# A change to a kernel

A Trainium2 kernel in raw Bass. Each change is traced through the code before it is run; then its result is given, and at the end why.

## The inputs

The reference program's inputs, by name, type and shape:

~~~text
L0_attn_h: float32 [2, 2048, 256]
L0_attn_gamma: float32 [256]
L0_attn_beta: float32 [256]
L0_attn_Wq: float32 [256, 1024]
L0_attn_bq: float32 [1024]
L0_attn_Wk: float32 [256, 1024]
L0_attn_bk: float32 [1024]
L0_attn_Wv: float32 [256, 1024]
L0_attn_bv: float32 [1024]
L0_attn_Wo: float32 [1024, 256]
L0_attn_bo: float32 [256]
L0_ffn_w_gate: int32 [768, 256]
L0_ffn_w_up: int32 [768, 256]
L0_ffn_w_down: int32 [256, 768]
~~~

## The kernel

This version passes the check below. Parts that the changes do not touch are left out, as marked.

~~~python
from contextlib import ExitStack
import concourse.bass as bass
from concourse import mybir
ALU = mybir.AluOpType
ACT = mybir.ActivationFunctionType
AX = mybir.AxisListType
F32 = mybir.dt.float32
F32R = mybir.dt.float32r
BF16 = mybir.dt.bfloat16
I32 = mybir.dt.int32
P = 128
BATCH, SEQ, DM = 2, 2048, 256
HEADS, DK = 16, 64
HID = 768
PAIRS = HEADS // 2
TT = SEQ // P
KC = DM // P
MC = HID // P
QKV = 3 * P
TG = 4
GROUPS = TT // TG
OC = HEADS * DK // P
SCALE = DK ** -0.5
DEQ = 1.0 / 127.0
EPS = 1e-5
MASKED = -1e30
ROWS = 2 * TT
COUPLES = ROWS // 2
def postln_block_kernel(nc, h, gamma, beta, wqkv, bqkv, wo, bo, wgate_t, wup_t, wdown_t,
                        cos, sin, ident, ident2, mask, attn, out):
    with ExitStack() as ctx:
        def sb(name, shape, dt):
            return ctx.enter_context(nc.sbuf_tensor(name, shape, dt))
        def sem(name):
            return ctx.enter_context(nc.semaphore(name))
# ... lines 36 to 53 left out
        with ExitStack() as ctx_attn:
            def sba(name, shape, dt):
                return ctx_attn.enter_context(nc.sbuf_tensor(name, shape, dt))
# ... lines 57 to 75 left out
        def split_sb(name, n):
            t = sb(name, [P, 2, n], F32R)
            return [t[:, 0, :], t[:, 1, :]]
# ... lines 79 to 97 left out
        with ExitStack() as ctx_ps:
            s_ps = ctx_ps.enter_context(nc.psum_tensor("s_ps", [P, 4, 512], F32))
            t_ps = ctx_ps.enter_context(nc.psum_tensor("t_ps", [P, 3, 512], F32))
            o_ps = ctx_ps.enter_context(nc.psum_tensor("o_ps", [P, 512], F32))
        s_bank = [s_ps[:, i, :] for i in range(4)]
        gu_ps = ctx.enter_context(nc.psum_tensor("gu_ps", [P, 4, 512], F32))
        y_ps = ctx.enter_context(nc.psum_tensor("y_ps", [P, TG * DM], F32))[:, :]
        z_ps = ctx.enter_context(nc.psum_tensor("z_ps", [P, TG * DM], F32))[:, :]
# ... lines 106 to 118 left out
        a_hi = sem("a_hi")
        a_lo = sem("a_lo")
        w_in = sem("w_in")
        w_hi = sem("w_hi")
        w_lo = sem("w_lo")
        qkv_done = sem("qkv_done")
        qkv_copied = sem("qkv_copied")
        v_hi = sem("v_hi")
        v_lo = sem("v_lo")
        biased = sem("biased")
        rope_mul = sem("rope_mul")
        roped = sem("roped")
        b_scaled = sem("b_scaled")
        b_in = [sem(f"b_in{i}") for i in range(2)]
        qk_turned = sem("qk_turned")
        qk_hi_done = sem("qk_hi_done")
        qk_lo_done = sem("qk_lo_done")
        scored = sem("scored")
        max_part = sem("max_part")
# ... lines 138 to 142 left out
        pv_done = sem("pv_done")
        o_out = sem("o_out")
        o_turned = sem("o_turned")
        r_sum = sem("r_sum")
# ... lines 147 to 171 left out
        x_lo = sem("x_lo")
        gate_up = sem("gate_up")
        silu_done = sem("silu_done")
        hid_done = sem("hid_done")
        hid_hi = sem("hid_hi")
        hid_lo = sem("hid_lo")
        z_done = sem("z_done")
        tile_done = sem("tile_done")
        out_stored = sem("out_stored")
        MUL, TURN_QK, EXP, TURN, PV, FIN = 4, 2, -1, -2, -4, -6
        order = [(0, t) for t in range(TT)] + [(1, t) for t in range(TT)]
        def row(j):
            return order[j % ROWS]
        def row_units(j):
            return [(j, u) for u in range(row(j)[1] // 4 + 1)]
        def width(x):
            return min(4, row(x[0])[1] + 1 - 4 * x[1])
        NU = sum(len(row_units(j)) for j in range(ROWS))
        assert NU % 4 == 0
        def units_to(j):
            return NU * (j // ROWS) + sum(len(row_units(a)) for a in range(j % ROWS + 1))
        def unit_no(x):
            return units_to(x[0] - 1) + x[1]
        NPART = sum(len(row_units(j)) for j in range(ROWS) if len(row_units(j)) > 1)
        def parts_to(j):
            return NPART * (j // ROWS) + sum(len(row_units(a)) for a in range(j % ROWS + 1)
                                             if len(row_units(a)) > 1)
        class Steps:
            def __init__(self, kind):
                self.rows = range(0 if kind == "first" else -ROWS, ROWS if kind == "last" else 2 * ROWS)
                self.steps = range(-MUL if kind == "first" else 0, ROWS - FIN if kind == "last" else ROWS)
            def tile(self, i, stage):
                return [i + stage] if i + stage in self.rows else []
            def units(self, i, stage):
                return row_units(i + stage) if i + stage in self.rows else []
            def couple(self, i, stage):
                return [(i + stage) // 2] if i + stage in self.rows else []
            def final(self, i):
                return self.couple(i, FIN) if i % 2 == 0 else []
        WEIGHTS_A, WEIGHTS_B, BIAS_A, BIAS_B = TT - 2, 2 * TT - 4, TT + 4, 4
        FIRST, MIDDLE, LAST = Steps("first"), Steps("middle"), Steps("last")
        ring = []
        for i in range(ROWS):
            tr = [("turn",) + x for x in MIDDLE.units(i, TURN)]
            ring += tr[0:1] + [("out", 2 * c, 0) for c in MIDDLE.final(i)] + [("mul", i + MUL, 0)]
            ring += tr[1:2] + [("qk", i + TURN_QK, 0)] + tr[2:4]
        while len(ring) % 3:
            ring.append(None)
        slots = {x: n for n, x in enumerate(ring) if x}
        ring_step = {"turn": -TURN, "out": -FIN, "mul": -MUL, "qk": -TURN_QK}
        def slot(x):
            kind, j, u = x
            pairs = (j + ring_step[kind]) // ROWS
            return slots[(kind, j - pairs * ROWS, u)] + pairs * len(ring)
        def bank(kind, j, u=0):
            return t_ps[:, slot((kind, j, u)) % 3, :]
        def use_before(seq, x):
            n = slot(x) - 3
            while True:
                pairs, y = n // len(ring), ring[n % len(ring)]
                if y is not None:
                    y = (y[0], y[1] + pairs * ROWS, y[2])
                    if y[1] in seq.rows:
                        return y
                    if y[1] + ring_step[y[0]] < seq.steps[0]:
                        return None
                n -= 3
        block = ctx.enter_context(nc.Block())
        @block.sync
        def _(sp):
            for dst, src in ((cos_sb[:, :, :], cos), (sin_sb[:, :, :], sin), (id_f[:, :], ident),
                             (id_2[:, :], ident2), (id_b[:, :], mask[0]), (mask_b[:, :], mask[1]),
                             (gam[:, :], gamma),
                             (bet[:, :], beta)):
                sp.dma_start(dst, src).then_inc(const_in, 16)
            sp.wait_ge(primed, 1)
            with sp.Fori(0, BATCH) as b:
# ... lines 249 to 251 left out
                def load_w(cols):
                    for j in range(3):
                        sp.dma_start(w_raw[:, :, j, :],
                                     wqkv[j, :, bass.ds(cols, P)].rearrange("(k p) n -> p k n", p=P))\
                          .then_inc(w_in, 16)
                def load_b(head, cols):
                    here = slice(head * DK, (head + 1) * DK)
                    for j in range(3):
                        sp.dma_start(b_qkv[:, j, here],
                                     bqkv[j, bass.ds(cols, DK)].partition_broadcast(P)).then_inc(b_in[head], 16)
                load_w(0)
                load_b(0, 0)
                load_b(1, DK)
                def pair(pr, last):
                    it = b * PAIRS + pr
                    split = sp.snap(it * 4 + 4)
                    biases_used = [sp.snap(it * ROWS + TT), sp.snap(it * ROWS + 2 * TT)]
                    divided = [sp.snap(it * COUPLES + COUPLES // 2), sp.snap(it * COUPLES + COUPLES)]
                    cols = [sp.snap(pr * P), sp.snap(pr * P + DK)]
                    next_cols = [sp.snap(pr * P + P), sp.snap(pr * P + (P + DK))]
                    all_stored = sp.snap(b * (16 * PAIRS) + (16 * PAIRS + 16))
                    all_projected = sp.snap(it * ROWS + ROWS)
                    if not last:
                        sp.wait_ge(w_lo, split)
                        load_w(next_cols[0])
                    for head in range(2):
                        if not last:
                            sp.wait_ge(biased, biases_used[head])
                            load_b(head, next_cols[head])
                        elif head == 1:
                            sp.wait_ge(qkv_done, all_projected)
                            for dst, src, k in ((wo_raw, wo, OC), (wg_raw, wgate_t, KC), (wu_raw, wup_t, KC),
                                                (wd_raw, wdown_t, MC)):
                                if dst is wd_raw:
                                    sp.wait_ge(o_stored[0], all_stored)
                                sp.dma_start(dst.rearrange("p (k n) -> p k n", k=k),
                                             src.rearrange("(k p) n -> p k n", p=P)).then_inc(cw_in, 16)
                        sp.wait_ge(normed, divided[head])
                        sp.dma_start(attn[bass.ds(b, 1), :, bass.ds(cols[head], DK)]
# ... lines 291 to 297 left out
                sp.dma_start(bo_sb[:, :], bo.partition_broadcast(P)).then_inc(bo_in, 16)
                def load_o(rows):
                    sp.dma_start(o_all, attn[bass.ds(b, 1), bass.ds(rows, TG * P), :]
                                 .rearrange("a (t p) n -> p (a t) n", p=P)).then_inc(o_in, 16)
                def load_h(rows):
                    sp.dma_start(h_g.rearrange("p (t d) -> p t d", t=TG),
                                 h[bass.ds(b, 1), bass.ds(rows, TG * P), :]
                                 .rearrange("a (t p) d -> p (a t) d", p=P)).then_inc(hg_in, 16)
                def store_out(rows):
                    sp.dma_start(out[bass.ds(b, 1), bass.ds(rows, TG * P), :]
                                 .rearrange("a (t p) d -> p (a t) d", p=P),
                                 out_g.rearrange("p (t d) -> p t d", t=TG)).then_inc(out_stored, 16)
                load_o(0)
                load_h(0)
                with sp.Fori(0, GROUPS - 1) as g:
                    c = b * GROUPS + g
                    turned_o, added, done = sp.snap(c * OC + OC), sp.snap(c + 1), sp.snap(c + 2)
                    rows, next_rows = sp.snap(g * (TG * P)), sp.snap(g * (TG * P) + TG * P)
                    sp.wait_ge(c_turned, turned_o)
                    load_o(next_rows)
                    sp.wait_ge(x_added, added)
                    load_h(next_rows)
                    sp.wait_ge(tile_done, done)
                    store_out(rows)
                last_done = sp.snap(b * GROUPS + GROUPS + 1)
                sp.wait_ge(tile_done, last_done)
                store_out((GROUPS - 1) * TG * P)
            sp.wait_ge(out_stored, 16 * BATCH * GROUPS + 16)
            for head in range(2):
                sp.wait_ge(o_stored[head], 16 * BATCH * PAIRS + 16)
        @block.gpsimd
        def _(pool):
            pool.wait_ge(const_in, 16 * 8)
            def tile(n, head, t):
                x = qkv_f[t % 4]
                here = slice(head * DK, (head + 1) * DK)
                pool.wait_ge(qkv_copied, n + 1)
                nc.gpsimd.tensor_tensor(x[:, :, :], x[:, :, :], b_qkv[:, :, here], ALU.add).then_inc(biased, 1)
                pool.wait_ge(biased, n + 1)
                pool.wait_ge(roped, 2 * n + 8)
                x4 = x[:, 0:2, :].rearrange("p v (a d) -> p (v a) d", a=2)
                nc.gpsimd.tensor_tensor(rope_s[:, :, :].rearrange("p v (a d) -> p (v a) d", a=2), x4,
                                        sin_sb[:, t, :].unsqueeze(1).broadcast_to([P, 4, DK // 2]),
                                        ALU.mult).then_inc(rope_mul, 1)
                pool.wait_ge(rope_mul, 2 * n + 1)
                nc.gpsimd.tensor_tensor(x4, x4, cos_sb[:, t, :].unsqueeze(1).broadcast_to([P, 4, DK // 2]),
                                        ALU.mult).then_inc(rope_mul, 1)
                pool.wait_ge(rope_mul, 2 * n + 2)
                pool.wait_ge(qk_turned, n + 1)
                half = DK // 2
                for a, op in ((0, ALU.subtract), (1, ALU.add)):
                    c = x[:, 0:2, a * half:(a + 1) * half].unsqueeze(2).broadcast_to([P, 2, 2, half])
                    s = rope_s[:, :, (1 - a) * half:(2 - a) * half].unsqueeze(2).broadcast_to([P, 2, 2, half])
                    nc.gpsimd.tensor_tensor(rope_d[t % 2][:, :, :, a * half:(a + 1) * half], c, s, op)\
                      .then_inc(roped, 1)
                pool.wait_ge(v_hi, n + 1)
                nc.gpsimd.tensor_tensor(v_st[:, t, head, 1, :], x[:, 2, :], v_st[:, t, head, 0, :].bitcast(F32),
                                        ALU.subtract).then_inc(v_lo, 1)
            with pool.Fori(0, BATCH * PAIRS) as it:
                for j in range(ROWS):
                    head, t = row(j)
                    if t == 0:
                        pool.wait_ge(b_scaled, it * 2 + (head + 1))
                    tile(it * ROWS + j, head, t)
        @block.scalar
        def _(act):
            act.wait_ge(const_in, 16 * 8)
            act.wait_ge(primed, 1)
            with act.Fori(0, BATCH) as b:
                act.wait_ge(out_stored, b * (16 * GROUPS) + 16)
                act.wait_ge(a_eps, b + 1)
                nc.scalar.activation(std[:, :], mv[:, :, 1], ACT.Sqrt).then_inc(a_std, 1)
                for i in range(KC * GROUPS):
# ... lines 371 to 376 left out
                    act.wait_ge(a_affine, b * 8 + (i + 1))
                    nc.scalar.activation(hn[:, 0, k, 512 * g:512 * (g + 1)], hn_f[i % 2], ACT.Copy)\
                      .then_inc(a_hi, 1)
                def weights(n, head):
                    act.wait_ge(w_in, n * 48 + 48)
                    wh = w_hl[:, 0, :, :].rearrange("p k (j n) -> p k j n", j=3)
                    here = slice(head * DK, (head + 1) * DK)
                    nc.scalar.activation(wh[:, :, 0, here], w_raw[:, :, 0, here], ACT.Copy, scale=SCALE)\
                      .then_inc(w_hi, 1)
                    nc.scalar.activation(wh[:, :, 1:3, here], w_raw[:, :, 1:3, here], ACT.Copy).then_inc(w_hi, 1)
                def bias(n, head):
                    act.wait_ge(b_in[head], n * 48 + 48)
                    here = slice(head * DK, (head + 1) * DK)
                    nc.scalar.activation(b_qkv[:, 0, here], b_qkv[:, 0, here], ACT.Copy, scale=SCALE)\
                      .then_inc(b_scaled, 1)
                def run(seq, it):
                    def copy_qkv(j):
                        n = it * ROWS + j
                        act.wait_ge(qkv_done, n + 1)
                        act.wait_ge(v_lo, n + 1)
                        act.wait_ge(roped, n * 2 + 2)
                        nc.scalar.activation(qkv_f[j % 4][:, :, :], bank("mul", j)[:, 0:3 * DK]
                                             .rearrange("p (j d) -> p j d", j=3), ACT.Copy).then_inc(qkv_copied, 1)
                    def copy_v(j):
                        head, t = row(j)
                        act.wait_ge(biased, it * ROWS + (j + 1))
                        nc.scalar.activation(v_st[:, t, head, 0, :], qkv_f[j % 4][:, 2, :], ACT.Copy).then_inc(v_hi, 1)
                    def qk_hi_part(j):
                        head, t = row(j)
                        act.wait_ge(qk_turned, it * ROWS + (j + 3))
                        nc.scalar.activation(qk_hi[:, head:4:2, t * P:(t + 1) * P],
                                             bank("qk", j)[:, 0:2 * P].rearrange("p (v n) -> p v n", v=2), ACT.Copy)\
                          .then_inc(qk_hi_done, 1)
                    def hi_part(x):
                        j, u = x
                        n, t = width(x), row(j)[1]
                        if j - 4 in seq.rows:
                            act.wait_ge(pv_done, it * COUPLES + (j // 2 - 1))
                        act.wait_ge(turned, it * NU + (unit_no(x) + 1))
                        nc.scalar.activation(
                            pt_hi[:, (j // 2) % 2, 4 * u:4 * u + n, (t % 2) * P:(t % 2 + 1) * P],
                            bank("turn", j, u)[:, 0:n * P].rearrange("p (k q) -> p k q", k=n), ACT.Copy)\
                          .then_inc(p_hi, 1)
                    def exp_part(x):
                        j, u = x
                        head, t = row(j)
                        w = width(x) * P
                        act.wait_ge(maxed, it * ROWS + (j + 1))
                        if j - 2 in seq.rows and u == 0:
                            act.wait_ge(turned, it * NU + units_to(j - 2))
                        nc.scalar.activation(probs[:, j % 2, 512 * u:512 * u + w],
                                             s_bank[unit_no(x) % 4][:, 0:w], ACT.Exp,
                                             bias=nmax[:, j % 2:j % 2 + 1],
                                             accum_out=rsum[:, head * TT + t, u:u + 1]).then_inc(exped, 1)
                    def copy_out(c):
                        act.wait_ge(pv_done, it * COUPLES + (c + 1))
                        if 2 * c - 2 in seq.rows:
                            act.wait_ge(o_turned, it * COUPLES + c)
                        nc.scalar.activation(o_sum[:, :], o_ps[:, 0:2 * P], ACT.Copy).then_inc(o_out, 1)
                    for i in seq.steps:
                        tr, ex = seq.units(i, TURN), seq.units(i, EXP)
                        for k in range(4):
                            for x in tr[k:k + 1]:
                                hi_part(x)
                            for x in ex[k:k + 1]:
                                exp_part(x)
                            if k == 0:
                                for j in seq.tile(i, MUL - 1):
                                    copy_v(j)
                                for j in seq.tile(i, MUL):
                                    copy_qkv(j)
                            if k == 1:
                                for j in seq.tile(i, TURN_QK):
                                    qk_hi_part(j)
                        if i % 2 == 1:
                            for c in seq.couple(i, PV):
                                copy_out(c)
                        if i == BIAS_B:
                            bias(it, 1)
                        if seq is not LAST:
                            if i == WEIGHTS_A:
                                act.wait_ge(qkv_done, it * ROWS + TT)
                                weights(it + 1, 0)
                            if i == WEIGHTS_B:
                                act.wait_ge(qkv_done, it * ROWS + 2 * TT)
                                weights(it + 1, 1)
                            if i == BIAS_A:
# ... lines 464 to 468 left out
                with act.Fori(1, PAIRS - 1) as pr:
                    run(MIDDLE, b * PAIRS + pr)
                run(LAST, b * PAIRS + (PAIRS - 1))
                act.wait_ge(cw_in, b * 64 + 64)
                for dst, raw in ((wo_hl, wo_raw), (wg_hl, wg_raw), (wu_hl, wu_raw), (wd_hl, wd_raw)):
                    nc.scalar.activation(dst[0], raw, ACT.Copy).then_inc(cw_hi, 1)
                def attn_hi(c):
                    for k in range(OC):
                        act.wait_ge(c_turned, c * OC + (k + 1))
                        nc.scalar.activation(o_t[0][:, 512 * k:512 * (k + 1)], gu_bank[k % 4], ACT.Copy)\
                          .then_inc(c_hi, 1)
                def root(n):
                    act.wait_ge(ln_eps, n + 1)
                    nc.scalar.activation(std[:, 0:TG], mv[:, 0:TG, 1], ACT.Sqrt).then_inc(ln_std, 1)
                def ffn_hi(c):
                    act.wait_ge(ln_rows, c * TG + TG)
                    nc.scalar.activation(x1_keep, x1_g, ACT.Copy).then_inc(x_kept, 1)
                    for k in range(KC):
                        act.wait_ge(x_turned, c * KC + (k + 1))
# ... lines 488 to 511 left out
        def _(dve):
            nc.vector.memset(rsum[:, :, :], 0.0).then_inc(ones_ready, 1)
            nc.vector.memset(rstd[:, 0:1], 0.0).then_inc(qk_turned, 2)
            nc.vector.memset(rstd[:, 1:2], 0.0).then_inc(v_lo, 4)
            nc.vector.memset(rstd[:, 2:3], 0.0).then_inc(roped, 8)
            nc.vector.memset(nmax[:, 1:2], 0.0).then_inc(tile_done, 1)
            nc.vector.memset(rinv[:, :], 0.0).then_inc(out_stored, 16)
# ... lines 519 to 522 left out
            with dve.Fori(0, BATCH) as b:
# ... lines 524 to 530 left out
                dve.wait_ge(a_aggr, b * (TT + 1) + (TT + 1))
                nc.vector.tensor_scalar(mv[:, :, 1], mv[:, :, 1], EPS, None, ALU.add).then_inc(a_eps, 1)
                dve.wait_ge(a_std, b + 1)
                nc.vector.reciprocal(rstd[:, :], std[:, :]).then_inc(a_rstd, 1)
# ... lines 535 to 544 left out
                def weights(n, head):
                    dve.wait_ge(w_in, n * 48 + 48)
                    dve.wait_ge(w_hi, n * 4 + (2 * head + 2))
                    wv = w_hl[:, :, :, :].rearrange("p a k (j n) -> p a k j n", j=3)
                    here = slice(head * DK, (head + 1) * DK)
                    nc.vector.scalar_tensor_tensor(
                        wv[:, 1, :, 0, here], w_raw[:, :, 0, here], SCALE, wv[:, 0, :, 0, here].bitcast(F32),
                        ALU.mult, ALU.subtract).then_inc(w_lo, 1)
                    nc.vector.tensor_tensor(
                        wv[:, 1, :, 1:3, here], w_raw[:, :, 1:3, here], wv[:, 0, :, 1:3, here].bitcast(F32),
                        ALU.subtract).then_inc(w_lo, 1)
                def run(seq, it):
                    def qk_lo_part(j):
                        head, t = row(j)
                        here = slice(t * P, (t + 1) * P)
                        src = bank("qk", j)
                        dve.wait_ge(qk_hi_done, it * ROWS + (j + 1))
                        nc.vector.tensor_tensor(k_lo[:, head, here], src[:, P:2 * P],
                                                qk_hi[:, 2 + head, here].bitcast(F32), ALU.subtract)\
                          .then_inc(qk_lo_done, 1)
                        nc.vector.tensor_tensor(qk_hi[DK:P, head, here], src[DK:P, 0:P],
                                                qk_hi[DK:P, head, here].bitcast(F32), ALU.subtract)\
                          .then_inc(qk_lo_done, 1)
                    def unit_max(x):
                        j, u = x
                        n = len(row_units(j))
                        if j - 2 in seq.rows and u == 0:
                            dve.wait_ge(exped, it * NU + units_to(j - 2))
                        dve.wait_ge(scored, it * NU + (unit_no(x) + 1))
                        scores = s_bank[unit_no(x) % 4][:, 0:width(x) * P]
                        if n == 1:
                            nc.vector.tensor_reduce(nmax[:, j % 2:j % 2 + 1], scores, AX.X, ALU.max, negate=True)\
                              .then_inc(maxed, 1)
                            return
                        nc.vector.tensor_reduce(nmax_part[:, j % 2, u:u + 1], scores, AX.X, ALU.max, negate=True)\
                          .then_inc(max_part, 1)
                        if u == n - 1:
                            dve.wait_ge(max_part, it * NPART + parts_to(j))
                            nc.vector.tensor_reduce(nmax[:, j % 2:j % 2 + 1], nmax_part[:, j % 2, 0:n],
                                                    AX.X, ALU.min).then_inc(maxed, 1)
                    def lo_part(x):
                        j, u = x
                        n, t = width(x), row(j)[1]
                        dve.wait_ge(p_hi, it * NU + (unit_no(x) + 1))
                        here = (slice(None), (j // 2) % 2, slice(4 * u, 4 * u + n),
                                slice((t % 2) * P, (t % 2 + 1) * P))
                        nc.vector.tensor_tensor(
                            pt_lo[here], bank("turn", j, u)[:, 0:n * P].rearrange("p (k q) -> p k q", k=n),
                            pt_hi[here].bitcast(F32), ALU.subtract).then_inc(p_lo, 1)
                    def invert(c):
                        head, t = row(2 * c)
                        rows = slice(head * TT + t, head * TT + t + 2)
                        nc.vector.tensor_reduce(rtot[:, rows], rsum[:, rows, :], AX.X, ALU.add).then_inc(r_sum, 1)
                        dve.wait_ge(r_sum, it * COUPLES + (c + 1))
                        nc.vector.reciprocal(rinv[:, rows], rtot[:, rows]).then_inc(r_inv, 1)
                    def divide(c):
                        head, t = row(2 * c)
                        rows = slice(head * TT + t, head * TT + t + 2)
                        if t == 0:
                            dve.wait_ge(o_stored[head], it * 16 + 16)
                        dve.wait_ge(o_turned, it * COUPLES + (c + 1))
                        dve.wait_ge(r_inv, it * COUPLES + (c + 1))
                        nc.vector.tensor_tensor(
                            o_norm[:, t:t + 2, head * DK:(head + 1) * DK],
                            bank("out", 2 * c)[:, 0:2 * DK].rearrange("p (a d) -> p a d", a=2),
                            rinv[:, rows].unsqueeze(2).broadcast_to([P, 2, DK]), ALU.mult).then_inc(normed, 1)
                    for i in seq.steps:
                        tr, sc = seq.units(i, TURN), seq.units(i, 0)
                        for k in range(4):
                            for x in tr[k:k + 1]:
                                lo_part(x)
                            for x in sc[k:k + 1]:
                                unit_max(x)
                            if k == 0:
                                for c in seq.final(i):
                                    divide(c)
                            if k == 1:
                                for j in seq.tile(i, TURN_QK):
                                    qk_lo_part(j)
                        if i % 2 == 0:
                            for c in seq.couple(i, PV):
                                invert(c)
                        if seq is not LAST:
                            if i == WEIGHTS_A:
# ... lines 629 to 634 left out
                with dve.Fori(1, PAIRS - 1) as pr:
                    run(MIDDLE, b * PAIRS + pr)
                run(LAST, b * PAIRS + (PAIRS - 1))
                for n, (dst, raw) in enumerate(((wo_hl, wo_raw), (wg_hl, wg_raw), (wu_hl, wu_raw),
# ... lines 639 to 641 left out
                def attn_lo(c):
                    for k in range(OC):
                        dve.wait_ge(c_hi, c * OC + (k + 1))
                        nc.vector.tensor_tensor(o_t[1][:, 512 * k:512 * (k + 1)], gu_bank[k % 4],
                                                o_t[0][:, 512 * k:512 * (k + 1)].bitcast(F32), ALU.subtract)\
                          .then_inc(c_lo, 1)
                def norm(x, n, rows_done):
# ... lines 649 to 654 left out
                    dve.wait_ge(ln_stats, n * (2 * TG + 1) + (2 * TG + 1))
                    nc.vector.tensor_scalar(mv[:, 0:TG, 1], mv[:, 0:TG, 1], EPS, None, ALU.add).then_inc(ln_eps, 1)
                    dve.wait_ge(ln_std, n + 1)
                    nc.vector.reciprocal(rstd[:, 0:TG], std[:, 0:TG]).then_inc(ln_rstd, 1)
# ... lines 659 to 663 left out
                def first_norm(c, n, first):
                    dve.wait_ge(hg_in, c * 16 + 16)
                    dve.wait_ge(y_done, c + 1)
                    if not first:
                        dve.wait_ge(x_kept, c)
                        dve.wait_ge(x_turned, c * KC)
                    nc.vector.scalar_tensor_tensor(x1_g, h_g, 2.0, y_ps, ALU.mult, ALU.add).then_inc(x_added, 1)
                    dve.wait_ge(x_added, c + 1)
                    if first:
                        dve.wait_ge(bo_in, c * 4 + 16)
                    x3 = x1_g.rearrange("p (t d) -> p t d", t=TG)
                    nc.vector.tensor_tensor(x3, x3, bo_sb[:, :].unsqueeze(1).broadcast_to([P, TG, DM]),
                                            ALU.add).then_inc(x_biased, 1)
                    dve.wait_ge(x_biased, c + 1)
                    norm(x1_g, n, ln_rows)
# ... lines 679 to 697 left out
                def second_norm(c, n):
                    dve.wait_ge(z_done, c + 1)
                    dve.wait_ge(x_kept, c + 1)
                    dve.wait_ge(out_stored, c * 16 + 16)
                    nc.vector.scalar_tensor_tensor(out_g, z_ps, DEQ, x1_keep, ALU.mult, ALU.add)\
                      .then_inc(z_added, 1)
                    dve.wait_ge(z_added, c + 2)
                    norm(out_g, n, out_rows)
                    dve.wait_ge(out_rows, c * TG + TG)
                    nc.vector.memset(pause[:, :], 0.0).then_inc(tile_done, 1)
# ... lines 708 to 718 left out
        def _(pe):
            def product(dst, lhs, rhs, first=True, last=True):
                nc.tensor.matmul(dst, lhs[0], rhs[0], start=first, stop=False)
                nc.tensor.matmul(dst, lhs[1], rhs[0], start=False, stop=False)
                return nc.tensor.matmul(dst, lhs[0], rhs[1], start=False, stop=last)
# ... lines 724 to 726 left out
            with pe.Fori(0, BATCH) as b:
# ... lines 728 to 737 left out
                def run(seq, it):
                    def ring_free(kind, j, u=0):
                        y = use_before(seq, (kind, j, u))
                        if y is None:
                            return
                        kind, j, u = y
                        if kind == "turn":
                            pe.wait_ge(p_lo, it * NU + (unit_no((j, u)) + 1))
                        elif kind == "out":
                            pe.wait_ge(normed, it * COUPLES + (j // 2 + 1))
                        elif kind == "mul":
                            pe.wait_ge(qkv_copied, it * ROWS + (j + 1))
                        else:
                            pe.wait_ge(qk_lo_done, it * (2 * ROWS) + (2 * j + 2))
                    def multiply(j):
                        head, t = row(j)
                        ring_free("mul", j)
                        if t == 0:
                            pe.wait_ge(w_lo, it * 4 + (4 * (j // ROWS) + 2 * head + 2))
                        here = slice(t * P, (t + 1) * P)
                        for k in range(KC):
                            last = product(bank("mul", j)[:, 0:3 * DK], [hn[:, a, k, here] for a in range(2)],
                                           [w_hl[:, a, k, :].rearrange("p (j h d) -> p j h d", j=3, h=2)[:, :, head, :]
                                            for a in range(2)], first=(k == 0), last=(k == KC - 1))
                        last.then_inc(qkv_done, 1)
                    def turn_qk(j):
                        ring_free("qk", j)
                        pe.wait_ge(roped, it * (2 * ROWS) + (2 * j + 10))
                        for v in range(2):
                            last = nc.tensor.transpose(bank("qk", j)[:, v * P:(v + 1) * P],
                                                       rope_d[j % 2][:, v, :, :].rearrange("p a d -> p (a d)"),
                                                       id_f[:, :])
                        last.then_inc(qk_turned, 1)
                    def scores(x):
                        j, u = x
                        head, t = row(j)
                        q = qk_hi[:, head, t * P:(t + 1) * P]
                        n = unit_no(x)
# ... lines 776 to 780 left out
                        if n >= 4 or seq is not FIRST:
                            pe.wait_ge(exped, it * NU + (n - 3))
                        nc.tensor.matmul(dst, q, qk_hi[:, 2 + head, k0:k0 + w], start=True, stop=False)
                        last = nc.tensor.matmul(dst, q, k_lo[:, head, k0:k0 + w], start=False, stop=not diag)
                        if diag:
                            last = nc.tensor.matmul(dst[:, w - P:w], id_b[:, :], mask_b[:, :],
                                                    start=False, stop=True)
                        last.then_inc(scored, 1)
                    def turn_probs(x):
                        j, u = x
                        ring_free("turn", j, u)
                        pe.wait_ge(exped, it * NU + (unit_no(x) + 1))
                        for k in range(width(x)):
                            last = nc.tensor.transpose(bank("turn", j, u)[:, k * P:(k + 1) * P],
                                                       probs[:, j % 2, (4 * u + k) * P:(4 * u + k + 1) * P],
                                                       id_f[:, :])
                        last.then_inc(turned, 1)
                    def pv_part(c, half, part):
                        head, t0 = row(2 * c)
                        n = t0 + 2
                        e = 4 * half + part
                        if e == 0:
                            pe.wait_ge(p_lo, it * NU + units_to(2 * c + 1))
                            pe.wait_ge(v_lo, it * ROWS + (2 * c + 6))
                            if 2 * c - 2 in seq.rows:
                                pe.wait_ge(o_out, it * COUPLES + c)
                        for k in range(e * n // 8, (e + 1) * n // 8):
                            c0 = P if k == n - 1 else 0
                            v = v_st[:, k, head, :, :].rearrange("p a d -> p (a d)")
                            for src in (pt_hi, pt_lo):
                                last = nc.tensor.matmul(o_ps[:, c0:2 * P], v, src[:, c % 2, k, c0:2 * P],
                                                        start=(k == 0 and src is pt_hi),
                                                        stop=(k == n - 1 and src is pt_lo),
                                                        skip_group_check=True)
                        if e == 7:
                            last.then_inc(pv_done, 1)
                    def turn_out(c):
                        ring_free("out", 2 * c)
                        pe.wait_ge(o_out, it * COUPLES + (c + 1))
                        for a in range(2):
                            last = nc.tensor.matmul(bank("out", 2 * c)[:, a * DK:(a + 1) * DK],
                                                    o_sum[:, a * P:(a + 1) * P], id_2[:, :],
                                                    start=True, stop=True)
                        last.then_inc(o_turned, 1)
                    if seq is FIRST:
                        pe.wait_ge(a_lo, b * 8 + 8)
                    for i in seq.steps:
                        tr, sc = seq.units(i, TURN), seq.units(i, 0)
                        for k in range(4):
                            for x in tr[k:k + 1]:
                                turn_probs(x)
                            if k == 0:
                                for c in seq.final(i):
                                    turn_out(c)
                            for c in seq.couple(i, PV):
                                pv_part(c, i % 2, k)
                            if k == 0:
                                for j in seq.tile(i, MUL):
                                    multiply(j)
                            if k == 1:
                                for j in seq.tile(i, TURN_QK):
                                    turn_qk(j)
                            for x in sc[k:k + 1]:
                                scores(x)
                run(FIRST, b * PAIRS)
                with pe.Fori(1, PAIRS - 1) as pr:
                    run(MIDDLE, b * PAIRS + pr)
                run(LAST, b * PAIRS + (PAIRS - 1))
                def project_out(c):
                    for t in range(TG):
                        for k in range(OC):
                            last = product(y_ps[:, t * DM:(t + 1) * DM],
                                           [x[:, 512 * k + t * P:512 * k + (t + 1) * P] for x in o_t],
                                           [x[:, k * DM:(k + 1) * DM] for x in wo_hl],
                                           first=(k == 0), last=(k == OC - 1))
                    last.then_inc(y_done, 1)
                def turn_attn(c):
                    pe.wait_ge(o_in, c * 16 + 16)
                    for k in range(OC):
                        if k >= 4:
                            pe.wait_ge(c_lo, c * OC + (k - 3))
                        for t in range(TG):
                            last = nc.tensor.transpose(gu_bank[k % 4][:, t * P:(t + 1) * P],
                                                       o_all[:, t, k * P:(k + 1) * P], id_f[:, :])
                        last.then_inc(c_turned, 1)
# ... lines 866 to 884 left out
                def ffn_down(c):
                    pe.wait_ge(hid_lo, c * MC + MC)
                    pe.wait_ge(z_added, c + 1)
                    for t in range(TG):
                        for m in range(MC):
                            last = product(z_ps[:, t * DM:(t + 1) * DM],
                                           [x[:, 512 * m + t * P:512 * m + (t + 1) * P] for x in hid_t],
                                           [x[:, m * DM:(m + 1) * DM] for x in wd_hl],
                                           first=(m == 0), last=(m == MC - 1))
                    last.then_inc(z_done, 1)
# ... lines 895 to 906 left out
_INS = ["h", "gamma", "beta", "wqkv", "bqkv", "wo", "bo", "wgate_t", "wup_t", "wdown_t",
        "cos", "sin", "ident", "ident2", "mask"]
def kernel(L0_attn_h, L0_attn_gamma, L0_attn_beta, L0_attn_Wq, L0_attn_bq, L0_attn_Wk, L0_attn_bk,
# ... lines 910 to 932 left out
    args = [nc.dram_tensor(f"in_{n}", arrays[n].shape, mybir.dt.from_np(arrays[n].dtype),
                           kind="ExternalInput").ap() for n in _INS]
    attn = nc.dram_tensor("attn", (BATCH, SEQ, HEADS * DK), F32, kind="Internal").ap()
    out = nc.dram_tensor("out", (BATCH, SEQ, DM), F32, kind="ExternalOutput").ap()
# ... lines 937 to 940 left out
~~~

## The check

Each version is built for the chip and then run in the instruction-level simulator with its race detector on. The run must end, and the outputs must be finite and agree with the reference within bounds. A version can fail by a data race, a semaphore race, a deadlock, NaN or inf, wrong values, a read of memory that it has not written, or a refusal by the build. The simulator fills memory that was never written with NaN and refuses most reads of bytes that still belong to an earlier tile. The race detector takes semaphore waits and drains, with what follows from them, as order. Queue order serves between TensorE's matmuls and transposes, except in the row-tile case below; on another engine it does not order a compute instruction's write after an earlier compute instruction's read, whatever the distance. It also counts as data races, when nothing orders them, two engines on one PSUM bank and 32-partition quadrant, reads included; two matmuls from different row tiles of one tiling mode into one bank and quadrant; and two Pool instructions in which different Q7 cores both read or both write the same 16 partitions, the cores being counted from each operand's start partition. A wait on an engine's compute instruction covers its earlier compute instructions. Most reads of SBUF or PSUM bytes last written under another tensor's name are refused, padding included.

## Change 1, to the kernel above

~~~diff
--- before.py
+++ after.py
@@ -125,7 +125,6 @@
         qkv_copied = sem("qkv_copied")
         v_hi = sem("v_hi")
         v_lo = sem("v_lo")
-        biased = sem("biased")
         rope_mul = sem("rope_mul")
         roped = sem("roped")
         b_scaled = sem("b_scaled")
@@ -178,7 +177,7 @@
         z_done = sem("z_done")
         tile_done = sem("tile_done")
         out_stored = sem("out_stored")
-        MUL, TURN_QK, EXP, TURN, PV, FIN = 4, 2, -1, -2, -4, -6
+        MUL, TURN_QK, EXP, TURN, PV, FIN = 5, 2, -1, -2, -4, -6
         order = [(0, t) for t in range(TT)] + [(1, t) for t in range(TT)]
         def row(j):
             return order[j % ROWS]
@@ -213,8 +212,8 @@
         ring = []
         for i in range(ROWS):
             tr = [("turn",) + x for x in MIDDLE.units(i, TURN)]
-            ring += tr[0:1] + [("out", 2 * c, 0) for c in MIDDLE.final(i)] + [("mul", i + MUL, 0)]
-            ring += tr[1:2] + [("qk", i + TURN_QK, 0)] + tr[2:4]
+            ring += tr[0:1] + [("mul", i + MUL, 0)] + tr[1:2] + [("qk", i + TURN_QK, 0)]
+            ring += tr[2:3] + [("out", 2 * c, 0) for c in MIDDLE.final(i)] + tr[3:4]
         while len(ring) % 3:
             ring.append(None)
         slots = {x: n for n, x in enumerate(ring) if x}
@@ -225,6 +224,8 @@
             return slots[(kind, j - pairs * ROWS, u)] + pairs * len(ring)
         def bank(kind, j, u=0):
             return t_ps[:, slot((kind, j, u)) % 3, :]
+        def o_half(c):
+            return o_ps[:, (c % 2) * 2 * P:(c % 2 + 1) * 2 * P]
         def use_before(seq, x):
             n = slot(x) - 3
             while True:
@@ -276,7 +277,7 @@
                         load_w(next_cols[0])
                     for head in range(2):
                         if not last:
-                            sp.wait_ge(biased, biases_used[head])
+                            sp.wait_ge(qkv_copied, biases_used[head])
                             load_b(head, next_cols[head])
                         elif head == 1:
                             sp.wait_ge(qkv_done, all_projected)
@@ -330,10 +331,7 @@
             pool.wait_ge(const_in, 16 * 8)
             def tile(n, head, t):
                 x = qkv_f[t % 4]
-                here = slice(head * DK, (head + 1) * DK)
                 pool.wait_ge(qkv_copied, n + 1)
-                nc.gpsimd.tensor_tensor(x[:, :, :], x[:, :, :], b_qkv[:, :, here], ALU.add).then_inc(biased, 1)
-                pool.wait_ge(biased, n + 1)
                 pool.wait_ge(roped, 2 * n + 8)
                 x4 = x[:, 0:2, :].rearrange("p v (a d) -> p (v a) d", a=2)
                 nc.gpsimd.tensor_tensor(rope_s[:, :, :].rearrange("p v (a d) -> p (v a) d", a=2), x4,
@@ -356,8 +354,6 @@
             with pool.Fori(0, BATCH * PAIRS) as it:
                 for j in range(ROWS):
                     head, t = row(j)
-                    if t == 0:
-                        pool.wait_ge(b_scaled, it * 2 + (head + 1))
                     tile(it * ROWS + j, head, t)
         @block.scalar
         def _(act):
@@ -390,16 +386,9 @@
                     nc.scalar.activation(b_qkv[:, 0, here], b_qkv[:, 0, here], ACT.Copy, scale=SCALE)\
                       .then_inc(b_scaled, 1)
                 def run(seq, it):
-                    def copy_qkv(j):
-                        n = it * ROWS + j
-                        act.wait_ge(qkv_done, n + 1)
-                        act.wait_ge(v_lo, n + 1)
-                        act.wait_ge(roped, n * 2 + 2)
-                        nc.scalar.activation(qkv_f[j % 4][:, :, :], bank("mul", j)[:, 0:3 * DK]
-                                             .rearrange("p (j d) -> p j d", j=3), ACT.Copy).then_inc(qkv_copied, 1)
                     def copy_v(j):
                         head, t = row(j)
-                        act.wait_ge(biased, it * ROWS + (j + 1))
+                        act.wait_ge(qkv_copied, it * ROWS + (j + 1))
                         nc.scalar.activation(v_st[:, t, head, 0, :], qkv_f[j % 4][:, 2, :], ACT.Copy).then_inc(v_hi, 1)
                     def qk_hi_part(j):
                         head, t = row(j)
@@ -432,7 +421,7 @@
                         act.wait_ge(pv_done, it * COUPLES + (c + 1))
                         if 2 * c - 2 in seq.rows:
                             act.wait_ge(o_turned, it * COUPLES + c)
-                        nc.scalar.activation(o_sum[:, :], o_ps[:, 0:2 * P], ACT.Copy).then_inc(o_out, 1)
+                        nc.scalar.activation(o_sum[:, :], o_half(c), ACT.Copy).then_inc(o_out, 1)
                     for i in seq.steps:
                         tr, ex = seq.units(i, TURN), seq.units(i, EXP)
                         for k in range(4):
@@ -443,8 +432,6 @@
                             if k == 0:
                                 for j in seq.tile(i, MUL - 1):
                                     copy_v(j)
-                                for j in seq.tile(i, MUL):
-                                    copy_qkv(j)
                             if k == 1:
                                 for j in seq.tile(i, TURN_QK):
                                     qk_hi_part(j)
@@ -565,6 +552,17 @@
                         nc.vector.tensor_tensor(qk_hi[DK:P, head, here], src[DK:P, 0:P],
                                                 qk_hi[DK:P, head, here].bitcast(F32), ALU.subtract)\
                           .then_inc(qk_lo_done, 1)
+                    def copy_qkv(j):
+                        head, t = row(j)
+                        n = it * ROWS + j
+                        if t == 0:
+                            dve.wait_ge(b_scaled, it * 2 + (2 * (j // ROWS) + head + 1))
+                        dve.wait_ge(qkv_done, n + 1)
+                        dve.wait_ge(v_lo, n + 1)
+                        dve.wait_ge(roped, n * 2 + 2)
+                        nc.vector.tensor_tensor(
+                            qkv_f[j % 4][:, :, :], bank("mul", j)[:, 0:3 * DK].rearrange("p (j d) -> p j d", j=3),
+                            b_qkv[:, :, head * DK:(head + 1) * DK], ALU.add).then_inc(qkv_copied, 1)
                     def unit_max(x):
                         j, u = x
                         n = len(row_units(j))
@@ -616,6 +614,9 @@
                             for x in sc[k:k + 1]:
                                 unit_max(x)
                             if k == 0:
+                                for j in seq.tile(i, MUL):
+                                    copy_qkv(j)
+                            if k == 2:
                                 for c in seq.final(i):
                                     divide(c)
                             if k == 1:
@@ -802,13 +803,13 @@
                         if e == 0:
                             pe.wait_ge(p_lo, it * NU + units_to(2 * c + 1))
                             pe.wait_ge(v_lo, it * ROWS + (2 * c + 6))
-                            if 2 * c - 2 in seq.rows:
-                                pe.wait_ge(o_out, it * COUPLES + c)
+                            if 2 * c - 4 in seq.rows:
+                                pe.wait_ge(o_out, it * COUPLES + (c - 1))
                         for k in range(e * n // 8, (e + 1) * n // 8):
                             c0 = P if k == n - 1 else 0
                             v = v_st[:, k, head, :, :].rearrange("p a d -> p (a d)")
                             for src in (pt_hi, pt_lo):
-                                last = nc.tensor.matmul(o_ps[:, c0:2 * P], v, src[:, c % 2, k, c0:2 * P],
+                                last = nc.tensor.matmul(o_half(c)[:, c0:2 * P], v, src[:, c % 2, k, c0:2 * P],
                                                         start=(k == 0 and src is pt_hi),
                                                         stop=(k == n - 1 and src is pt_lo),
                                                         skip_group_check=True)
@@ -829,7 +830,7 @@
                         for k in range(4):
                             for x in tr[k:k + 1]:
                                 turn_probs(x)
-                            if k == 0:
+                            if k == 2:
                                 for c in seq.final(i):
                                     turn_out(c)
                             for c in seq.couple(i, PV):
~~~

### Trace

1. The diff, in its order.
 - `biased` goes.
 - `MUL` goes from 4 to 5.
 - The ring of `t_ps` banks is reordered, with "out" placed after `tr[2:3]`.
 - `o_half(c)` names columns 0:256 or 256:512 of `o_ps`.
 - SP `load_b` waits on `qkv_copied`.
 - Pool drops the bias add and its waits on `biased` and `b_scaled`.
 - ACT drops `copy_qkv`; `copy_v` waits on `qkv_copied`; `copy_out` reads `o_half(c)`.
 - DVE gains `copy_qkv` with the add, and `divide` moves to k == 2.
 - PE: `pv_part` waits `o_out` >= c-1 rather than c and writes `o_half(c)`; `turn_out` moves to k == 2.

2. Bias path. `copy_qkv` on DVE reads one PSUM operand and one SBUF operand and writes F32 SBUF, which is legal: the Trainium skill's PSUM page allows VectorE at most one tensor input from PSUM. Does it see a scaled bias?
 - For j=0 it waits `b_scaled` >= 2*it+1, for j=16 it waits 2*it+2, and for j=32 it waits 2*it+3.
 - `bias(it,1)` runs at ACT step 4, before the use at step 11. The next pair's head 0 is needed at step 27; `BIAS_A` is 20, though its body is partly left out.
 - `load_b` overwrites only after `qkv_copied` reaches it*32+16 or it*32+32, so the old reads are finished. Closed by `sp.wait_ge(qkv_copied, biases_used[head])`.

3. `qkv_f[j % 4]` reuse. DVE writes row j over row j-4. `v_lo` is primed with 4, so `v_lo` >= n+1 means row j-4 has its low part, which followed `v_hi` and so the ACT read. `roped` is primed with 8, so 2n+2 means both roped increments of row j-4. All Pool and ACT reads of that buffer are covered. For j=0 of the first batch the primes alone meet both waits. ACT `copy_v(j)` and Pool `tile` then wait `qkv_copied` >= n+1. Nothing is left open here.

4. Does MUL=5 with four buffers deadlock? At DVE step i, `copy_qkv(i+5)` needs Pool's tile i+1. That tile needs `qkv_copied` from step i-4, `copy_v(i+1)` from ACT step i-3, and `qk_turned` n+1, primed with 2, so `turn_qk(i-1)` from PE step i-3. All lie behind. Weights: `multiply(32)` at step 27 needs `w_lo` from `WEIGHTS_A` at step 14. `WEIGHTS_B` at 28 waits for row 31's `qkv_done`, from PE step 26. No cycle appears.

5. Ring order. PE in a step issues turn0, mul, turn1, qk, turn2, out, turn3, and the ring lists the same order.
 - With one or two turn units, "out" can follow mul by three or fewer slots, so it may wait `qkv_copied` of the same step. DVE does that copy at k == 0, after `unit_max` of unit 0, whose `scores` PE has already issued.
 - turn3 can wait `qk_lo_done` of the same step, done by DVE at k == 1, for which PE has already issued the k == 1 scores.
 - turn2 waits on mul, again k == 0 work.
 These waits point backwards, and each bank is released by its last reader's semaphore.

6. `o_ps`. It is `[P, 512]` F32: 2048 bytes per partition, one bank. Both halves lie in that bank, and both accesses span all partitions, hence the same quadrants. Data first: the group for c begins with start=True at k=0, c0=0, which clears the whole bank's written-bits. Couple c-1 ended its accumulation at e == 7 earlier on PE, and its data bytes remain. The values are therefore fine, and half c%2 is protected by `o_out` >= c-1, meaning `copy_out(c-2)` is done.

7. Question: is PE's write for couple c ordered after ACT's read for couple c-1? PE starts `pv_part(c, 0, 0)` at step 2c+4. ACT performs `copy_out(c-1)` at the end of step 2c+3. The wait on it, `o_out` >= it*COUPLES + c, is gone from `pv_part`. It remains in `turn_out(c-1)`, now at k == 2 of step 2c+4, which comes after parts 0 and 1.

8. Real numbers, FIRST, c=3: n = 8, step 10. Part 0 covers `range(0, 1)`, so k=0 is multiplied into columns 256:512. The waits are `o_out` >= 2, so copies 0 and 1 only. `copy_out(2)` reads columns 0:256 once `pv_done` >= 3, which PE gives at the end of step 9. For c=2, n=6, part 0 is empty but part 1 is `range(0, 1)`, also before k == 2: the pair already meets at step 8. With c=1, n=4, part 1 is `range(0, 1)`; its wait is absent (2c-4 = -2 is not in FIRST rows), so step 6 shows the same pair against `copy_out(0)`.

9. Could another chain order it? For c=3:
 - `turn_probs` of row 8 at step 10 waits `exped` for row 8, issued by ACT at step 9 before `copy_out(2)`.
 - `p_lo` to `units_to(7)` rests on `p_hi` of row 7, at ACT step 9, also before the copy.
 - `v_lo` 2c+6 rests on `copy_v` of row 7 at step 3.
 - Ring waits reach the latest qk, mul or turn of step 9; their ACT parts (`qk_hi_part` at k == 1, `hi_part`) precede the copy.
 - `scores` of row 9 waits `exped` n-3, which reaches row 8 at the most.
 - The roped wait of `turn_qk` rests on older `copy_v` calls.
 A wait on an ACT instruction covers earlier ACT instructions, not the later `copy_out`. No chain contains it.

10. In a middle trip with c=7, n=16, part 0 issues k=0 and 1, four matmuls, right behind the waits, so the overlap recurs; the last pair has it too. In the other direction, `copy_out(c-1)` waits `pv_done` for c-1 and `o_turned` for c-2, which say nothing about writes of couple c. The skill's PSUM page says a TensorE write and a ScalarE read of one bank and quadrant collide even at disjoint columns.

11. Remaining: `divide` at k == 2 waits `o_turned`, and `turn_out` at k == 2 waits `o_out`, so `o_sum` and the out bank stay ordered; `copy_out(c)` waits `o_turned` >= c.

12. Weighing. The bias, ring and `MUL` moves close. The halved `o_ps` bank leaves PE writes and ACT reads of one bank and quadrant unordered in nearly every couple of every pair, beginning with the first pair. The column split does not remove that conflict. The forecast is a PSUM bank conflict reported as a data race, between `pv_part(c)` and `copy_out(c-1)`.

Verdict before the run: it fails with a data race (chance of passing: 4 in 100).

### Result

The version failed with a data race.

~~~text
PsumBankConflict: PSUM bank conflict (core 0): PE WRITE(o_ps) and the earlier Activation READ(o_ps) both use PSUM bank 7, partitions 0-31, and nothing orders them: the earlier instruction is Activation instruction #52 and engine PE is only synchronized with Activation instructions through #51.
Prior Instruction I-1144 : ACT Activation wait:S[pv_done]>=R[Activation_tmp_1141] out=[dt.float32@o_sum_set:[[256, 128], [1, 256]]] in=[dt.float32@o_ps_set:[[512, 128], [1, 256]], 0, 1, 0] func=ActivationFunctionType.Copy  update:S[o_out]++1
Current Instruction I-8376 :  PE Matmult out=[dt.float32@o_ps_set+256:[[512, 128], [1, 256]]] in=[dt.float32r@pt_hi_set+4096:[[8192, 128], [1, 256]], dt.float32r@v_st_set:[[4096, 128], [1, 128]]] start_tensor_calc=True stop_tensor_calc=False tile_size=(128, 128) tile_position=(0, 0) 
~~~

## Trying a fix

Step 7 already found this fault. PE's `Matmult` at `o_ps_set+256` meets the `Activation` read of columns 0:256 in bank 7; PE is synchronized only through #51, the read is #52. `pv_part(c)` must again wait for `copy_out(c-1)`; `s_ps`, `t_ps` and `o_ps` fill all eight banks.

~~~diff
--- before.py
+++ after.py
@@ -804,6 +804,6 @@
                             pe.wait_ge(p_lo, it * NU + units_to(2 * c + 1))
                             pe.wait_ge(v_lo, it * ROWS + (2 * c + 6))
-                            if 2 * c - 4 in seq.rows:
-                                pe.wait_ge(o_out, it * COUPLES + (c - 1))
+                            if 2 * c - 2 in seq.rows:
+                                pe.wait_ge(o_out, it * COUPLES + c)
                         for k in range(e * n // 8, (e + 1) * n // 8):
                             c0 = P if k == n - 1 else 0
~~~

The wait at `e == 0` puts every matmul of couple c after `copy_out(c-1)`, which itself follows `pv_done` for c-1, so neither direction of the bank conflict stays open. No cycle arises: that copy needs `o_turned` only through `turn_out(c-2)`, issued by PE at step 2c+2. The bias move, `MUL` of 5, the new ring and the column halves stay. The remaining risk is a hidden fault in those moves or in left-out lines. Chance of passing: 88 in 100.

The patched version passed the check.

The pass confirms that the restored wait, not separate banks, clears the conflict; the patched version was not run on a chip. The patch cures the fault and gives up the overlap of couple c's matmuls with `copy_out(c-1)`, so `o_half` no longer buys one. "Every matmul of couple c" is too wide: `if 2 * c - 2 in seq.rows` skips c=0 in FIRST. The bias, ring and `MUL` moves passed together, none tested alone.

## Why change 1 failed

The rule that decides the case comes from the Trainium skill's PSUM page: TensorE and another engine are kept apart by bank and 32-partition quadrant, not by address. Before the change, `pe.wait_ge(o_out, it * COUPLES + c)` stood ahead of part 0 and ordered the pair.

By that page a chip is harmed whenever the two accesses overlap in time: a collision error, and mostly wrong data for the reader. Not run on a chip.

The trace in hindsight. The forecast was right. Steps 6 to 8 decided it: one bank of 2048 bytes, the weakened `o_out` wait, and the early parts ahead of `turn_out`. Step 8 worked c=3 first but also named the c=1 case at step 6, with k=0 in part 1, which fits the operands in the message. Step 9's search for another chain agrees with the message's account of how far PE is synchronized. Step 5 is wrong for one turn unit: "out" then stands two slots after mul and three after turn0, so it waits `p_lo` for turn0. Only with two units does it wait `qkv_copied` of the same step. The `p_lo` wait points backwards as well, so the step's conclusion stands.

The failing run showed the conflict for one pair and did not test the bias, ring and `MUL` steps by itself. The patched version keeps those edits and passed with them. Step 2 notes that the `BIAS_A` body is partly left out.

To carry over. When a PSUM tensor is split in two to loosen a wait between TensorE and another engine, compute whether the halves fall in different banks or quadrants. If they share both, every write of one engine must still be ordered against the other engine's accesses to either half, by a wait or by what follows from one.
